# Second-half layer-1 value products split into two 64-row matmul chains, with a two-bank evacuation, inside the next image's head loop

A Trainium2 kernel in Tile, reviewed for correctness before it was run.

## The reference

~~~python
import numpy as np
import jax
import jax.numpy as jnp
def _softmax(x, axis=-1):
    return jax.nn.softmax(x, axis=axis)
def _gelu(x):
    return jax.nn.gelu(x, approximate=True)
def _silu(x):
    return jax.nn.silu(x)
def _sigmoid(x):
    return jax.nn.sigmoid(x)
def _layernorm(x, axis=-1, eps=1e-5):
    m = jnp.mean(x, axis=axis, keepdims=True)
    v = jnp.var(x, axis=axis, keepdims=True)
    return (x - m) / jnp.sqrt(v + eps)
def _scatter_add(tgt, idx, src, axis=0):
    return tgt.at[idx].add(src)
def _segment_sum(src, seg, n):
    return jax.ops.segment_sum(src, seg, n)
kernel_name = 'mk_conv_seq_d2_conv_nchw512_367a32'
def setup_inputs(seed: int = 0):
    np.random.seed(seed)
    _w = jnp.asarray
    def _rec_inputs():
        import jax
        import jax.numpy as jnp
        _gk = jax.random.key(seed)
        x = -0.0002928 + 1 * jax.random.normal(jax.random.fold_in(_gk, 1), (8, 512, 32, 32), jnp.float32)
        return x
    x = _rec_inputs()
    def _L0_conv_setup():
        import jax, jax.numpy as jnp
        import numpy as np
        NHEAD = 8
        GROUPS = 32
        EPS = 1e-05
        def group_norm(x, scale, bias):
            b, c, h, w = x.shape
            xg = x.reshape(b, GROUPS, c // GROUPS, h, w)
            mu = xg.mean(axis=(2, 3, 4), keepdims=True)
            var = xg.var(axis=(2, 3, 4), keepdims=True)
            xg = (xg - mu) * jax.lax.rsqrt(var + EPS)
            return xg.reshape(b, c, h, w) * scale[None, :, None, None] + bias[None, :, None, None]
        key = jax.random.key(seed)
        ks = jax.random.split(key, 3)
        B, C, H, W = (8, 512, 32, 32)
        s = 0.02
        return {'x': jax.random.normal(ks[0], (B, C, H, W), jnp.float32), 'gn1_scale': jnp.ones((C,), jnp.float32), 'gn1_bias': jnp.zeros((C,), jnp.float32), 'w_qkv': jax.random.normal(ks[1], (3 * C, C), jnp.float32) * s, 'b_qkv': jnp.zeros((3 * C,), jnp.float32), 'w_proj': jax.random.normal(ks[2], (C, C), jnp.float32) * s, 'b_proj': jnp.zeros((C,), jnp.float32), 'gn2_scale': jnp.ones((C,), jnp.float32), 'gn2_bias': jnp.zeros((C,), jnp.float32)}
    _L0_conv_all = _L0_conv_setup()
    _L0_conv_in = {k: v for k, v in _L0_conv_all.items() if k in ('gn1_scale', 'gn1_bias', 'w_qkv', 'b_qkv', 'w_proj', 'b_proj', 'gn2_scale', 'gn2_bias', )}
    del _L0_conv_all
    def _L1_conv_setup():
        import jax, jax.numpy as jnp
        import numpy as np
        def _weight_norm(v, g):
            return g[:, None] * v / jnp.linalg.norm(v, axis=1, keepdims=True)
        key = jax.random.key(seed)
        k0, k1, k2 = jax.random.split(key, 3)
        B, C, H, W = (4, 512, 64, 64)
        x = jax.random.normal(k0, (B, C, H, W), dtype=jnp.float32)
        v_qkv = jax.random.normal(k1, (3 * C, C), dtype=jnp.float32) * 0.02
        g_qkv = jnp.ones((3 * C,), dtype=jnp.float32)
        v_out = jax.random.normal(k2, (C, C), dtype=jnp.float32) * 0.02
        g_out = jnp.ones((C,), dtype=jnp.float32)
        return {'x': x, 'v_qkv': v_qkv, 'g_qkv': g_qkv, 'v_out': v_out, 'g_out': g_out}
    _L1_conv_all = _L1_conv_setup()
    _L1_conv_in = {k: v for k, v in _L1_conv_all.items() if k in ('v_qkv', 'g_qkv', 'v_out', 'g_out', )}
    del _L1_conv_all
    return {
        "x": x,
        "L0_conv_gn1_scale": _L0_conv_in["gn1_scale"],
        "L0_conv_gn1_bias": _L0_conv_in["gn1_bias"],
        "L0_conv_w_qkv": _L0_conv_in["w_qkv"],
        "L0_conv_b_qkv": _L0_conv_in["b_qkv"],
        "L0_conv_w_proj": _L0_conv_in["w_proj"],
        "L0_conv_b_proj": _L0_conv_in["b_proj"],
        "L0_conv_gn2_scale": _L0_conv_in["gn2_scale"],
        "L0_conv_gn2_bias": _L0_conv_in["gn2_bias"],
        "L1_conv_v_qkv": _L1_conv_in["v_qkv"],
        "L1_conv_g_qkv": _L1_conv_in["g_qkv"],
        "L1_conv_v_out": _L1_conv_in["v_out"],
        "L1_conv_g_out": _L1_conv_in["g_out"],
    }
def reference(x, L0_conv_gn1_scale, L0_conv_gn1_bias, L0_conv_w_qkv, L0_conv_b_qkv, L0_conv_w_proj, L0_conv_b_proj, L0_conv_gn2_scale, L0_conv_gn2_bias, L1_conv_v_qkv, L1_conv_g_qkv, L1_conv_v_out, L1_conv_g_out):
    import jax
    import jax.numpy as jnp
    def _L0_conv_ref(x, gn1_scale, gn1_bias, w_qkv, b_qkv, w_proj, b_proj, gn2_scale, gn2_bias):
        import jax, jax.numpy as jnp
        import numpy as np
        NHEAD = 8
        GROUPS = 32
        EPS = 1e-05
        def group_norm(x, scale, bias):
            b, c, h, w = x.shape
            xg = x.reshape(b, GROUPS, c // GROUPS, h, w)
            mu = xg.mean(axis=(2, 3, 4), keepdims=True)
            var = xg.var(axis=(2, 3, 4), keepdims=True)
            xg = (xg - mu) * jax.lax.rsqrt(var + EPS)
            return xg.reshape(b, c, h, w) * scale[None, :, None, None] + bias[None, :, None, None]
        b, c, h, w = x.shape
        n = h * w
        ch = c // NHEAD
        hn = group_norm(x, gn1_scale, gn1_bias)
        qkv = jnp.einsum('bchw,oc->bohw', hn, w_qkv) + b_qkv[None, :, None, None]
        qkv = qkv.reshape(b * NHEAD, 3 * ch, n)
        q, k, v = jnp.split(qkv, 3, axis=1)
        scale = ch ** (-0.25)
        wgt = jnp.einsum('bct,bcs->bts', q * scale, k * scale)
        wgt = jax.nn.softmax(wgt, axis=-1)
        a = jnp.einsum('bts,bcs->bct', wgt, v).reshape(b, c, h, w)
        out = jnp.einsum('bchw,oc->bohw', a, w_proj) + b_proj[None, :, None, None]
        out = group_norm(out, gn2_scale, gn2_bias)
        return x + out
    def _L1_conv_ref(x, v_qkv, g_qkv, v_out, g_out):
        import jax, jax.numpy as jnp
        import numpy as np
        def _weight_norm(v, g):
            return g[:, None] * v / jnp.linalg.norm(v, axis=1, keepdims=True)
        B, C, H, W = x.shape
        w_qkv = _weight_norm(v_qkv, g_qkv)
        w_out = _weight_norm(v_out, g_out)
        xt = x.reshape(B, C, H * W)
        qkv = jnp.einsum('oc,bcn->bon', w_qkv, xt)
        rms = jnp.sqrt(jnp.mean(jnp.square(qkv), axis=1, keepdims=True)) + 0.0001
        qkv = qkv / rms
        q, k, v = jnp.split(qkv, 3, axis=1)
        scores = jnp.einsum('bci,bcj->bij', q, k) * C ** (-0.5)
        attn = jax.nn.softmax(scores, axis=-1)
        h = jnp.einsum('bij,bcj->bci', attn, v)
        h = jnp.einsum('oc,bcn->bon', w_out, h).reshape(B, C, H, W)
        return (x + h) * 2.0 ** (-0.5)
    def _gn(v, G=32, eps=1e-5):
        B_, C_, H_, W_ = v.shape
        g = v.reshape(B_, G, C_ // G, H_, W_)
        m = jnp.mean(g, axis=(2, 3, 4), keepdims=True)
        s = jnp.var(g, axis=(2, 3, 4), keepdims=True)
        return ((g - m) / jnp.sqrt(s + eps)).reshape(v.shape)
    def _ln_c(v, eps=1e-6):
        m = jnp.mean(v, axis=1, keepdims=True)
        s = jnp.var(v, axis=1, keepdims=True)
        return (v - m) / jnp.sqrt(s + eps)
    def _ln_t(v, eps=1e-5):
        m = jnp.mean(v, axis=-1, keepdims=True)
        s = jnp.var(v, axis=-1, keepdims=True)
        return (v - m) / jnp.sqrt(s + eps)
    def _to_tokens(v):
        B_, C_, H_, W_ = v.shape
        return v.reshape(B_, C_, H_ * W_).transpose(0, 2, 1)
    def _from_tokens(t, like):
        B_, C_, H_, W_ = like.shape
        return t.transpose(0, 2, 1).reshape(B_, C_, H_, W_)
    x = _L0_conv_ref(x, L0_conv_gn1_scale, L0_conv_gn1_bias, L0_conv_w_qkv, L0_conv_b_qkv, L0_conv_w_proj, L0_conv_b_proj, L0_conv_gn2_scale, L0_conv_gn2_bias)
    x = _L1_conv_ref(x, L1_conv_v_qkv, L1_conv_g_qkv, L1_conv_v_out, L1_conv_g_out)
    return x
_drawn_inputs = setup_inputs
def setup_inputs(seed=0):
    import zlib
    import numpy as np
    out = dict(_drawn_inputs(seed))
    spreads = {'L0_conv_gn1_scale': (1.0, 0.6),
     'L0_conv_gn1_bias': (0.0, 0.1),
     'L0_conv_b_qkv': (0.0, 0.1),
     'L0_conv_b_proj': (0.0, 0.1),
     'L0_conv_gn2_scale': (1.0, 0.2),
     'L0_conv_gn2_bias': (0.0, 0.1),
     'L1_conv_g_qkv': (1.0, 0.2),
     'L1_conv_g_out': (1.0, 0.2)}
    factors = {}
    for name, (base, spread) in spreads.items():
        noise = np.random.default_rng([zlib.crc32(name.encode()), seed]).standard_normal(out[name].shape)
        drawn = base * np.exp(spread * noise) if base else spread * noise
        out[name] = jnp.asarray(drawn.astype(out[name].dtype))
    for name, factor in factors.items():
        out[name] = (out[name] * factor).astype(out[name].dtype)
    return out
~~~

## The kernel before

This version passed the check below.

Parts that the change does not touch are left out, as marked.

~~~python
from contextlib import ExitStack
import concourse.bass as bass
import concourse.tile as tile
from concourse import mybir
from concourse.masks import make_identity
from concourse._compat import with_exitstack
F32 = mybir.dt.float32
I32 = mybir.dt.int32
AF = mybir.ActivationFunctionType
ALU = mybir.AluOpType
AX = mybir.AxisListType
P = 128
PSUM = bass.MemoryType.PSUM
DRAM = bass.MemoryType.DRAM
G1S, G1B, BQ, BK, BV, BP, G2S, G2B, GQKV, GOUT, NCOLS = 0, 4, 8, 12, 16, 20, 24, 28, 32, 44, 48
A11, A12, A22, S1, S2, S3, S4 = range(7)
class InOrder:
    def __init__(self, tc, engine):
        self._pin, self._engine = tc.keep_in_program_order, engine
    def __getattr__(self, name):
        call = getattr(self._engine, name)
        return lambda *args, **kw: self._pin(call(*args, **kw))
class Slots:
    def __init__(self, pool, tag, count):
        self.pool, self.free, self.held = pool, [f"{tag}{k}" for k in range(count)], {}
    def take(self, shape, name):
        t = self.pool.tile(shape, F32, tag=(tag := self.free.pop(0)), name=name)
# ... lines 28 to 49 left out
):
    nc = tc.nc
    B, C, H, W = x.shape
    N = H * W
    NH, D, GROUPS = 8, C // 8, 32
    CI, NT, HN = C // P, N // P, N // 2
    GS = C // GROUPS
    EPS = 1e-5
# ... lines 58 to 61 left out
    const = ctx.enter_context(tc.tile_pool(name="const", bufs=1))
    slots = Slots(ctx.enter_context(tc.tile_pool(name="slots", bufs=1)), "s", 7)
    weights = ctx.enter_context(tc.tile_pool(name="weights", bufs=1))
    pair = ctx.enter_context(tc.tile_pool(name="pair", bufs=2))
    prob = ctx.enter_context(tc.tile_pool(name="prob", bufs=2))
    block = ctx.enter_context(tc.tile_pool(name="block", bufs=2))
    sum_pool = ctx.enter_context(tc.tile_pool(name="sums", bufs=2))
    small = ctx.enter_context(tc.tile_pool(name="small", bufs=3))
    dram = ctx.enter_context(tc.tile_pool(name="dram", bufs=1, space=DRAM))
    ps_s = ctx.enter_context(tc.tile_pool(name="ps_s", bufs=3, space=PSUM))
    ps_m = ctx.enter_context(tc.tile_pool(name="ps_m", bufs=2, space=PSUM))
    PE, VE, AC, PO, SY = (InOrder(tc, e) for e in (nc.tensor, nc.vector, nc.scalar, nc.gpsimd, nc.sync))
    def big(name, lead=CI):
        return slots.take([P, lead, CI * N // lead], name)
    def wide(name):
        return ps_s.tile([P, 2, HN], F32, tag="sc", name=name)
    def bank(name, n=HN):
        return ps_m.tile([P, n], F32, tag="mm", name=name)
    def matmuls(pm, terms):
        for k, (lhsT, rhs) in enumerate(terms):
            PE.matmul(pm, lhsT, rhs, start=(k == 0), stop=(k == len(terms) - 1))
            if k % 2:
                yield
# ... lines 85 to 98 left out
    g_rows = block.tile([4 * CI, P], F32, tag="pb", name="g_rows")
# ... lines 100 to 112 left out
    rows = const.tile([GQKV, P], F32, name="rows")
    def load_vectors():
        for r0, vec in ((G1S, gn1_scale), (G1B, gn1_bias), (BP, b_proj), (G2S, gn2_scale), (G2B, gn2_bias)):
            n = vec.shape[0] // P
            AC.dma_start(out=rows[r0 : r0 + n, :], in_=vec.rearrange("(r p) -> r p", p=P))
        bv = b_qkv.rearrange("(j hh t d) -> t j hh d", hh=2, t=3, d=D)
        for t in range(3):
            for hh in range(2):
                AC.dma_start(out=rows[BQ + 4 * t : BQ + 4 * t + 4, hh * D : (hh + 1) * D], in_=bv[t, :, hh, :])
    ident = const.tile([P, P], F32, name="ident")
    make_identity(nc, ident)
    NG = P // GS
    member = const.tile([P, NG], F32, name="member")
    VE.tensor_reduce(member, ident.rearrange("p (g s) -> p g s", s=GS), AX.X, ALU.add)
    gavg = const.tile([P, NG, GS], F32, name="gavg")
# ... lines 128 to 131 left out
    ones = const.tile([P, P], F32, name="ones")
    VE.memset(ones, 1.0)
    root2 = const.tile([P, P], F32, name="root2")
    VE.memset(root2, 2.0 ** 0.5)
    shift = const.tile([P, 1], F32, name="shift")
    VE.memset(shift, -16.0)
    cols = const.tile([P, NCOLS], F32, name="cols")
    bqs = const.tile([P, CI], F32, name="bqs")
    bpd = const.tile([P, 2], F32, name="bpd")
    bkq = const.tile([P, CI], F32, name="bkq")
    def col(base, i):
        return cols[:, base + i : base + i + 1]
    def rsqrt_steps(r, v, n, name):
        t = small.tile([P, 4 * CI], F32, tag="rs_t", name=f"rs_{name}")[:, :n]
# ... lines 146 to 154 left out
    CH = C // 2
# ... lines 156 to 161 left out
    far = {
        name: dram.tile(shape, F32, tag=f"far_{name}", name=f"far_{name}")
# ... lines 164 to 166 left out
    far["qk0"] = dram.tile([P, 2, CI, P], F32, tag="far_qk0", name="far_qk0")
    far["qk7"] = dram.tile([P, 14, C - P], F32, tag="far_qk7", name="far_qk7")
    near = {}
    far_rinv = dram.tile([NT, P], F32, tag="far_rinv", name="far_rinv")
    def place(name, b):
        tag, shape = places[name]
        near[name] = weights.tile(shape, F32, tag=f"w_{tag}", name=f"{name}_{b}")
# ... lines 174 to 191 left out
    def turn(wrows, dst, k, scale=1.0):
        for half in range(2):
            pt = ps_s.tile([P, 2, CI, P], F32, tag="sc", name=f"wT_{k}_{half}")
            for jj in range(2):
                for ci in range(CI):
                    PE.transpose(pt[:, jj, ci, :], wrows[:, 2 * half + jj, ci * P : (ci + 1) * P], ident)
            o = dst[:, :, 2 * half * P : 2 * (half + 1) * P].rearrange("p ci (jj o) -> p jj ci o", jj=2)
            for jj in range(2):
# ... lines 200 to 205 left out
    class GroupNorm:
        def __init__(self, mv, n, g0, b0, name, bank=bank):
            self.mv, self.n, self.g0, self.b0, self.name, self.bank = mv, n, g0, b0, name, bank
        def new(self, tag):
            return small.tile([P, CI], F32, tag=f"gn_{tag}", name=f"{tag}_{self.name}")[:, : self.n]
        def mean_steps(self):
            mv, n = self.mv, self.n
            pm = self.bank(f"pm_{self.name}")
            PE.matmul(pm[:, :n], gavg, mv[:, :, 0], start=True, stop=True)
            yield
            self.mean, self.d = self.new("mean"), self.new("d")
# ... lines 217 to 222 left out
        def coeff_steps(self):
            n = self.n
            pv = self.bank(f"pv_{self.name}")
            PE.matmul(pv[:, :n], gavg, self.d, start=True, stop=True)
            yield
            ve, self.a, self.c = self.new("ve"), self.new("a"), self.new("c")
# ... lines 229 to 240 left out
    class Norm1:
        def __init__(self, b, xt, bank=bank):
            self.b, self.xt = b, xt
            self.st = small.tile([P, CI, 2, 6], F32, tag="gn_st1", name=f"st1_{b}")
            self.mv = small.tile([P, CI, 2], F32, tag="gn_mv1", name=f"mv1_{b}")
            self.gn = GroupNorm(self.mv, CI, G1S, G1B, f"1_{b}", bank)
        def stats(self, ci, k):
            gn_stats(self.st[:, ci], self.xt[:, ci, :], k)
# ... lines 249 to 260 left out
    RG, TG = 2, 2 * P
    NB = N // P
    STEPS, LAG = CI * NB, 5
    halves = (slice(0, D), slice(D, P))
    def project_qk(b, j, hn):
        qk = pair.tile([P, 2, N], F32, tag="qk", name=f"qk_{b}_{j}")
        kp = qk[:, 1, :].rearrange("p (be m) -> p be m", be=4)
        def pieces():
            for t in (1, 0):
                w = near["qk"][:, t]
                for th in range(2):
                    hs = slice(th * HN, (th + 1) * HN)
                    pm = bank(f"pqk_{b}_{j}_{t}_{th}")
                    run(matmuls(pm, [(w[:, ci, j * P : (j + 1) * P], hn[:, ci, hs]) for ci in range(CI)]))
                    if t == 0:
# ... lines 276 to 285 left out
    def project_rows(b, j, hn, spare):
        qk = pair.tile([P, 2, N], F32, tag="qk", name=f"qk_{b}_{j}")
        kp = qk[:, 1, :].rearrange("p (be m) -> p be m", be=4)
        def pieces():
            for t in (1, 0):
                w = near["qk"][:, t, :, j * P : (j + 1) * P] if b < 2 else near["qk0"][:, t]
                bias = col(BK, j) if t else bqs[:, j : j + 1]
                for th in range(2):
                    hs = slice(th * HN, (th + 1) * HN)
                    pms = [bank(f"pqk_{b}_{j}_{t}_{th}_{r}") for r in range(2)]
                    for ci in range(CI):
                        for r in range(2):
                            PE.matmul(
                                pms[r],
                                w[halves[r], ci, :],
                                hn[halves[r], ci, hs],
                                start=(ci == 0),
                                stop=(ci == CI - 1),
# ... lines 304 to 309 left out
                    AC.activation(to, pms[0], AF.Identity, bias=bias)
                    AC.copy(rest, pms[1])
                    yield [lambda to=to, rest=rest: PO.tensor_add(to, to, rest)], []
        return qk, pieces()
    class Sums:
        def __init__(self, b, hn):
            self.hn, self.t24, self.t3 = hn, place("t24", b), near["v_"].rearrange("p (ci n) -> p ci n", ci=CI)
        def steps(self):
            hn, t24, t3, (up, low) = self.hn, self.t24, self.t3, halves
            t1, t2 = slice(0, HN), slice(HN, N)
            SY.dma_start(out=t3[up], in_=hn[low, :, t2])
# ... lines 321 to 340 left out
        def right(self, half, n, k):
            rows = halves[half]
            if n == 0 or (n, half) in ((1, 0), (3, 1)):
                return self.hn[rows, k, HN:] if n == 0 else self.hn[rows, k, :HN]
            return (self.t24 if n + half == 2 else self.t3)[rows, k]
    def project_seven(b, j, right):
        qk = pair.tile([P, 2, N], F32, tag="qk", name=f"qk_{b}_{j}")
# ... lines 348 to 353 left out
        def add(to, a, b_):
            return lambda: PO.tensor_add(to, a, b_)
        adds = (
            ([add(tmp[1], tmp[1], tmp[0])], []),
# ... lines 358 to 361 left out
        def pieces():
            for n in range(4):
                pms = [bank(f"pq7_{b}_{j}_{n}_{r}") for r in range(2)]
                count, at = (CI, CI * n - 2) if n else (2, 0)
                for k in range(count):
                    for r in range(2):
                        PE.matmul(pms[r], w[halves[r], at + k, :], right(r, n, k), start=(k == 0), stop=(k == count - 1))
                if n == 0:
                    AC.copy(tmp[1], pms[0])
                    AC.copy(tmp[0], pms[1])
                elif n == 1:
                    AC.activation(q1, pms[0], AF.Identity, bias=bqs[:, j : j + 1])
                    AC.copy(k1, turned(pms[1]))
                elif n == 2:
                    AC.copy(q2, pms[0])
                    AC.activation(k2, turned(pms[1]), AF.Identity, bias=bkq[:, j : j + 1])
                else:
                    AC.copy(tmp[0], pms[1])
                    AC.copy(tmp[2], pms[0])
                yield adds[n]
        return qk, pieces()
    def project_v0(b, hn, v):
        for t2 in range(NT // 2):
            pm = wide(f"pv0_{b}_{t2}")
            for k in range(2):
                t = 2 * t2 + k
                run(matmuls(pm[:, k, :], [(hn[:, ci, t * P : (t + 1) * P], near["v"][:, ci, :]) for ci in range(CI)]))
                if k:
                    AC.copy(v[:, 2 * t2 : 2 * t2 + 2, :], pm)
                yield
    def project_v7(b, right, v):
        w = near["v7"]
        def unit(m):
            c = {f"{i + 1}{th + 1}": v[:, m + 4 * th, i * CH : (i + 1) * CH] for i in range(2) for th in range(2)}
            return Seven(
                f"v0_{b}_{m}", CH,
                lambda k, h: w[:, k, h, :], right(slice(m * P, (m + 1) * P)), c, lambda which: None, swap=True,
            ).steps()
        for m in (0, 2):
# ... lines 401 to 405 left out
    class Heads:
# ... lines 407 to 410 left out
        def scores(self, i):
            j, r = divmod(i, NB)
            qk = self.qk[j]
            self.ps = [ps_s.tile([P, N], F32, tag="sc", name=f"s0_{self.b}_{i}_{hh}") for hh in range(2)]
            for c in range(2):
                cs = slice(c * HN, (c + 1) * HN)
                for hh in range(2):
                    PE.matmul(
                        self.ps[hh][:, cs],
                        qk[halves[hh], 0, r * P : (r + 1) * P],
                        qk[halves[hh], 1, cs],
                        start=True,
                        stop=True,
                    )
        def softmax(self, i):
            p = prob.tile([P, 4, 2, N // 4], F32, tag="p", name=f"p0_{self.b}_{i}")
            tot = small.tile([P, 2], F32, tag="tot", name=f"tt0_{self.b}_{i}")
            for hh in range(2):
                ps = self.ps[hh]
                nmax = small.tile([P, 1], F32, tag=f"nmax{hh}", name=f"nm0_{self.b}_{i}_{hh}")
# ... lines 431 to 435 left out
        def turn(self):
# ... lines 437 to 441 left out
            if r == 0:
                self.pT[g] = slots.take([P, RG, 4, 2, NT, 32], f"pT_{self.b}_{g}")
            pb = block.tile([P, 4, 2, N // 4], F32, tag="pb", name=f"pb_{self.b}_{i}")
            VE.transpose(pb, p)
# ... lines 446 to 456 left out
        def values(self, g):
            j, t0 = g // (NB // RG), g % (NB // RG) * TG
            po = bank(f"po0_{self.b}_{g}", TG)
            if self.a is None:
                self.a = big(f"a_{self.b}")
            for s in range(NT):
                for hh in range(2):
                    ch = (2 * j + hh) * D
                    PE.matmul(
                        po[halves[hh], :],
                        self.v[:, s, ch : ch + D],
                        self.pT[g][:, :, :, hh, s, :],
                        start=(s == 0),
                        stop=(s == NT - 1),
                    )
            AC.activation(self.a[:, j, t0 : t0 + TG], po, AF.Identity, bias=col(BV, j))
            slots.give(f"pT_{self.b}_{g}")
            del self.pT[g]
# ... lines 475 to 491 left out
    def project_out_half(b, h, o):
        for j in range(CI):
            for th in range(2):
                pm = bank(f"ph_{b}_{j}_{th}")
                run(matmuls(pm, out_terms(h.a, j, th, range(CI // 2))))
                AC.activation(o[:, j, th * HN : (th + 1) * HN], pm, AF.Identity, bias=col(BP, j))
            yield
    class OutBegun:
        def __init__(self, b, h):
            self.pm = {}
            for j in range(CI - 1):
                self.pm[j] = wide(f"pp_{b}_{j}")
                for th in range(2):
                    for lhsT, rhs in out_terms(h.a, j, th, [CI // 2]):
                        PE.matmul(self.pm[j][:, th, :], lhsT, rhs, start=True, stop=False)
    def finish_last(b, h, xt, o, begun):
        def project_out(j, th, pm):
            terms = out_terms(h.a, j, th, range(CI // 2, CI))
            if j in begun.pm:
                PE.matmul(pm[:, th, :], *terms[1], start=False, stop=True)
            else:
                run(matmuls(pm[:, th, :], terms))
        st = small.tile([P, CI, 2, 6], F32, tag="gn_st2", name=f"st2_{b}")
        mv = small.tile([P, CI, 2], F32, tag="gn_mv2", name=f"mv2_{b}")
# ... lines 516 to 532 left out
    class RightSide:
        def __init__(self, xt, t12, t34):
            self.xt, self.t12, self.t34 = xt, t12, t34
        def sum_steps(self, j, engine=VE):
# ... lines 537 to 541 left out
            else:
# ... lines 543 to 547 left out
                yield
        def sums(self, j):
            run(self.sum_steps(j))
        def columns(self, cols):
# ... lines 552 to 558 left out
    class Seven:
# ... lines 560 to 563 left out
        def product(self, a, b, drain):
# ... lines 565 to 571 left out
            for h in range(2):
                l, r = self.left(a, h), self.right(b, h)
                if self.swap:
                    l, r = r, l
                PE.matmul(pm, l, r, start=(h == 0), stop=(h == 1))
            Seven.drains.append(lambda: drain(pm))
            if not first and not Seven.held:
                Seven.drain()
# ... lines 580 to 589 left out
        def steps(self):
# ... lines 591 to 594 left out
            def c11_first(pm):
                if self.bias:
                    AC.activation(c["11"], pm, AF.Identity, bias=self.bias[0])
                else:
                    AC.copy(c["11"], pm)
            def c22_first(pm):
                if self.bias:
# ... lines 602 to 614 left out
            for a, b, drain in (
                (A11, "B11", c11_first),
                (S2, "T2", lambda pm: add(c["12"], c["11"], pm)),
                (S3, "T3", c22_first),
                (A22, "T4", c21),
# ... lines 620 to 625 left out
    def finish_layer0(b, h, rhs, xt, v0):
        o, w = big(f"o_{b}"), near["proj7"]
        st = small.tile([P, CI, 2, 6], F32, tag="gn_st2", name=f"st2_{b}")
        mv = small.tile([P, CI, 2], F32, tag="gn_mv2", name=f"mv2_{b}")
        norm = GroupNorm(mv, CI, G2S, G2B, f"2_{b}")
        def unit(m):
# ... lines 632 to 634 left out
            return Seven(
                f"o_{b}_{m}", HN,
                lambda k, hh: w[:, k, hh, m * P : (m + 1) * P], rhs.columns(slice(0, HN)), c, lambda which: None,
                bias=(col(BP, m), bpd[:, m : m + 1]),
            ).steps()
# ... lines 640 to 645 left out
        for j in range(CI // 2 + 1, CI):
            rhs.sums(j)
        for m, u in enumerate(units):
            for k in range(6):
# ... lines 650 to 655 left out
        fetch("score", b)
        def products(n):
            for _ in range(n):
                next(v0)
        for j in range(CI):
            VE.bn_aggr(mv[:, j, :], st[:, j])
        Seven.hold()
        products(4)
        Seven.drain(3)
        norm.means()
        products(1)
        Seven.drain(1)
        coeffs = norm.coeff_steps()
        next(coeffs)
        products(3)
        run(coeffs)
        for j in range(CI):
# ... lines 673 to 676 left out
        for j in range(CI):
            (PO if j else VE).tensor_add(xt[:, j, :], xt[:, j, :], o[:, j, :])
        products(2)
        Seven.drain(2)
        products(2)
        Seven.drain(2)
        products(2)
        Seven.drain()
        run(v0)
        slots.give(f"tv_{b + 1}")
        slots.give(f"o_{b}")
    class Layer1:
        def __init__(self, b, xt):
            self.b, self.xt = b, xt
            self.rhs = RightSide(xt, *(block.tile([P, 2, 2, HN], F32, tag="pb", name=f"t{k}_{b}") for k in (12, 34)))
            self.right = self.rhs.columns
            self.e, self.sums = {}, {}
        def project(self, hn_next):
            b, xt = self.b, self.xt
            v = self.v = big(f"v1_{b}", NT)
            xy = prob.tile([P, 2, N], F32, tag="p", name=f"xy_{b}")
            acc, part = xy[:, 0, :], xy[:, 1, :]
            for cj in range(CI):
                py = wide(f"py_{b}_{cj}")
                for th in range(2):
                    hs = slice(th * HN, (th + 1) * HN)
                    run(matmuls(py[:, th, :], [(near["gram"][:, ci, cj * P : (cj + 1) * P], xt[:, ci, hs]) for ci in range(cj + 1)]))
                self.rhs.sums(cj)
                VE.tensor_mul(part if cj else acc, py.rearrange("p a f -> p (a f)"), xt[:, cj, :])
                if cj:
                    VE.tensor_add(acc, acc, part)
            ss = ps_m.tile([P, NT, 2], F32, tag="mm", name=f"ss_{b}")
            rinv = self.rinv = small.tile([P, NT], F32, tag="rinv", name=f"rinv_{b}")
            ms = small.tile([P, NT], F32, tag="ms", name=f"ms_{b}")
            rrow = part
            waiting = []
            def square_sums():
                for t in range(NT):
                    PE.matmul(ss[:, t, :], acc[:, t * P : (t + 1) * P], ones[:, :2], start=True, stop=True)
                VE.tensor_scalar(ms, ss[:, :, 0], 1.0 / (3 * C), 0.0, ALU.mult, ALU.max)
                rsqrt(rinv, ms, NT, f"r_{b}")
                VE.tensor_mul(rinv, rinv, ms)
                VE.tensor_scalar_add(rinv, rinv, 1e-4)
# ... lines 720 to 731 left out
            def score_unit(m):
# ... lines 733 to 741 left out
                return Seven(
                    f"u_{b}_{m}", HN,
                    lambda k, h: w[:, k, h, m * P : (m + 1) * P], self.right(slice(0, HN)), c, last,
                )
            def value_unit(m):
# ... lines 747 to 752 left out
                return Seven(
                    f"v_{b}_{m}", CH,
                    lambda k, h: w[:, k, h, :], self.right(slice(m * P, (m + 1) * P)), c, last, swap=True,
                )
            def sum_u():
                s12 = prob.tile([P, 2, 2, HN], F32, tag="p", name=f"s12_{b}")
                s34 = prob.tile([P, 2, 2, HN], F32, tag="p", name=f"s34_{b}")
                q1, q2 = halves_
                self.s12, self.s34 = s12, s34
                for th in range(2):
                    e[th] = big(f"e_{b}_{th}", NT)
                    self.sums[th] = sum_pool.tile([P, HN], F32, tag="esum", name=f"esum_{b}_{th}")
                VE.tensor_add(s12[:, 0], u[:, :2, q2], u[:, 2:, q2])
# ... lines 766 to 770 left out
                VE.tensor_sub(s34[:, 1], u[:, 2:, q1], s12[:, 1])
            def weight_unit(m):
                def left(k, h):
                    if k in (A11, A12, A22):
                        return u[:, 2 * (k != A11) + h, halves_[k == A22]]
                    return {S1: self.s12[:, 0], S2: self.s12[:, 1], S3: self.s34[:, 0], S4: self.s34[:, 1]}[k][:, h, :]
                c = {f"{th + 1}{i + 1}": e[th][:, m + 4 * i, :] for i in range(2) for th in range(2)}
                def last(which):
                    th, t = int(which[0]) - 1, m + 4 * (int(which[1]) - 1)
                    et, esum = c[which], self.sums[th]
                    AC.activation(et, et, AF.Exp, bias=shift, scale=rinv[:, t : t + 1])
                    done[th].append(et)
                    if len(done[th]) == 2:
                        PO.tensor_add(esum, *done[th])
                    elif len(done[th]) > 2:
                        PO.tensor_add(esum, esum, et)
                return Seven(f"e_{b}_{m}", HN, left, self.right(slice(m * P, (m + 1) * P)), c, last, swap=True)
            done = ([], [])
            for m in range(2):
                for k, _ in enumerate(score_unit(m).steps()):
                    if (m, k) == (0, 2):
                        square_sums()
                        broadcast()
            if b + 1 < B:
                for j in (1, 2):
                    fetch_qk(j, b + 1)
            sums = sum_u()
            for m in range(4):
                for k, _ in enumerate(value_unit(m).steps()):
                    if (m, k) in ((2, 0), (2, 4), (3, 1), (3, 5)):
                        next(sums, None)
            more = iter(())
            if b + 1 < B:
                place("v", b + 1)
                self.next = Sums(b + 1, hn_next)
                more = self.next.steps()
                next(more)
            for m in range(4):
                for _ in weight_unit(m).steps():
                    if m:
                        next(more, None)
            Seven.drain()
            Seven.half = None
            slots.give(f"u_{b}")
        def total(self, th):
            pe = ps_s.tile([P, HN], F32, tag="sc", name=f"pe_{self.b}_{th}")
            PE.matmul(pe, root2, self.sums[th], start=True, stop=True)
            VE.reciprocal(self.sums[th], pe)
        def products(self, th, c, between=None):
            self.po = bank(f"po1_{self.b}_{th}_{c}")
            e = self.e[th]
            terms = [(self.v[:, t, c * P : (c + 1) * P], e[:, t, :]) for t in (0, 4, 1, 5, 2, 6, 7, 3)]
            for k, _ in enumerate(matmuls(self.po, terms)):
                if k == 1 and between:
                    between()
        def keep(self, th, c):
            hs = slice(th * HN, (th + 1) * HN)
            share = near["v#"][:, N : N + HN] if self.b + 1 < B else self.po
            VE.tensor_mul(share, self.po, self.sums[th])
            VE.scalar_tensor_tensor(self.xt[:, c, hs], self.xt[:, c, hs], 2.0 ** -0.5, share, ALU.mult, ALU.add)
            if th == 1:
                SY.dma_start(out=ov[self.b, :, c, :], in_=self.xt[:, c, :])
    place("qk", 0)
    place("v", 0)
    gram = place("gram", 0)
    def turn_w0(t, name):
        turn(w0rows[t], near["v"] if t == 2 else near["qk"][:, t], name, QSCALE0 if t == 0 else 1.0)
    def operands_qk():
        (up, low), q, k = halves, near["qk"][:, 0], near["qk"][:, 1]
        s = big("s_qk", 2 * CI)
        s1, s2 = s[up, :CI, :], s[:, CI:, :]
        s3 = block.tile([P, CI, C], F32, tag="pb", name="s3_qk")[up]
        SY.dma_start(out=far["qk0"], in_=near["qk"][:, :, :, :P])
        SY.dma_start(out=s1, in_=k[low])
        PO.tensor_add(s1, k[up], s1)
        PO.tensor_sub(s2[up], s1, q[up])
        PO.tensor_sub(s3, q[up], k[up])
        SY.dma_start(out=s2[low], in_=s2[up])
        PO.tensor_sub(s2[low], q[low], s2[low])
        for rows, lo, hi, src in (
            (up, 0, 2, s1[:, :2]), (low, 0, 2, s1[:, 2:]), (up, 2, 6, q[up]), (low, 2, 6, k[low]), (up, 6, 10, s2[up]),
            (low, 6, 10, s3), (low, 10, 14, q[low]), (up, 10, 14, s2[low]),
        ):
            SY.dma_start(out=far["qk7"][rows, lo:hi, :], in_=src[:, :, P:])
    def operands(name, w, s7):
        q = [[w[:, 2 * j : 2 * j + 2, i * CH : (i + 1) * CH] for j in range(2)] for i in range(2)]
        op = [s7[i // 4][:, i % 4] for i in range(7)]
        VE.tensor_add(op[S1], q[1][0], q[1][1])
        VE.tensor_sub(op[S2], op[S1], q[0][0])
        VE.tensor_sub(op[S3], q[0][0], q[1][0])
        VE.tensor_sub(op[S4], q[0][1], op[S2])
        for i, part in ((A11, q[0][0]), (A12, q[0][1]), (A22, q[1][1])):
            PO.tensor_copy(op[i], part)
        SY.dma_start(out=far[name][:, :4], in_=s7[0])
        SY.dma_start(out=far[name][:, 4:], in_=s7[1][:, :3])
    pcol = bank("pcol_g", 4 * CI)
    PE.transpose(pcol, g_rows, ident[: 4 * CI, : 4 * CI])
    VE.tensor_copy(cols[:, GQKV:], pcol)
    nrm, ss = (small.tile([P, 4 * CI], F32, tag=f"wn_{k}", name=f"wn_{k}") for k in ("n", "ss"))
    pg = [t for k in range(2) for t in (lambda w: (w[:, 0], w[:, 1]))(wide(f"pG_{k}"))]
    VE.memset(gram, 0.0)
    for lo, hi in ((0, 2), (2, 4), (4, 8), (8, 12), (12, 16)):
        for i in range(lo, hi):
            sq = prob.tile([P, C], F32, tag="p", name=f"w1_{i}")
            AC.activation(sq, wrows[i], AF.Square, accum_out=ss[:, i : i + 1])
        rsqrt(nrm[:, lo:hi], ss[:, lo:hi], hi - lo, f"w1_{lo}")
        VE.tensor_mul(nrm[:, lo:hi], nrm[:, lo:hi], cols[:, GQKV + lo : GQKV + hi])
        for i in range(lo, hi):
            VE.tensor_scalar(wrows[i], wrows[i], nrm[:, i : i + 1], None, ALU.mult)
            for ci in range(CI if i < 3 * CI else 0):
                c0 = ci * P
                PE.matmul(
                    pg[ci][:, c0:], wrows[i][:, c0 : c0 + P], wrows[i][:, c0:], start=(i == 0), stop=(i == 3 * CI - 1)
                )
# ... lines 885 to 889 left out
    norm1.aggregate()
    pcol = bank("pcol", GQKV)
    PE.transpose(pcol, rows, ident[:GQKV, :GQKV])
    coeffs = norm1.gn.all_steps()
    next(coeffs)
# ... lines 895 to 909 left out
    def product(left, right, ci, name):
        pm = bank(f"{name}_{ci}")
        run(matmuls(pm, [(l[:, ci * P : (ci + 1) * P], r) for l, r in zip(left, right)]))
        return pm
# ... lines 914 to 923 left out
    operands("v7", near["v"], [prob.tile([P, 4, 2, CH], F32, tag="p", name=f"v7_{i}") for i in range(2)])
    operands("score", score, [block.tile([P, 4, 2, CH], F32, tag="pb", name=f"score7_{i}") for i in range(2)])
    for ci in range(CI):
        AC.copy(value[:, ci, :], product(wv, [woT[:, o, :] for o in range(CI)], ci, "pB"))
    for name in ("w1_qk", "w1_vo"):
        slots.give(name)
# ... lines 930 to 932 left out
    operands_qk()
    v0_0 = big("v0_0", NT)
    v0 = project_v0(0, x0, v0_0)
    for _ in range(NT // 2):
        next(v0)
    operands("value", value, [prob.tile([P, 4, 2, CH], F32, tag="p", name=f"value7_{i}") for i in range(2)])
# ... lines 939 to 947 left out
    heads, norm1, hn_next = Heads(0, x0, v0_0, qk0), None, None
    fills = [[lambda: next(v0)] for _ in range(CI)]
    laters = [[] for _ in range(CI)]
    heads.scores(0)
    for b in range(B):
        hn, more = heads.hn, b + 1 < B
        todo, due, rest = iter(()), [], []
        for i in range(STEPS):
# ... lines 956 to 964 left out
            if i < CI:
                fill, later = fills[i] + fill, laters[i]
            if r == 0:
                if j + 1 < CI:
                    heads.qk[j + 1], todo = project_seven(b, j + 1, one.next.right) if b else project_rows(
                        b, j + 1, hn, near["v#"]
                    )
                elif more:
                    qk_next, todo = project_rows(b + 1, 0, hn_next, place("spare", b))
                if j + 1 == CI:
                    slots.give(f"hn_{b}")
                    if not more:
                        o_last = big(f"o_{b}")
                        todo = project_out_half(b, heads, o_last)
            later.append(lambda: [f() for f in due])
            if b and more and i in (1, 2, 9, 10):
                later.append(lambda: norm1.apply((1, 2, 9, 10).index(i), PO))
            if not b:
                if i == CI:
                    hn_next = big(f"hn_{b + 1}")
                    norm1 = Norm1(b + 1, hn_next)
                if 0 <= i - CI < CI:
                    later.append(lambda: load_x(b + 1, hn_next, i - CI))
                if 0 <= i - CI - 2 < 2 * CI:
                    later.append(lambda: norm1.stats((i - CI - 2) // 2, i % 2))
                k = i - 3 * CI - 2
                if k == 0:
                    coeffs = norm1.gn.all_steps()
                    early += [norm1.aggregate, lambda: next(coeffs)]
                elif 0 < k < 8:
                    early.append(lambda: next(coeffs, None))
                if 0 <= k - 7 < CI // 2:
                    for ci in range(2):
                        later.append(lambda ci=ci: norm1.apply(2 * (k - 7) + ci, PO))
            if b and i == NB:
                fetch_qk(CI - 1, b)
# ... lines 1001 to 1005 left out
            if more and m >= 0:
# ... lines 1007 to 1009 left out
                if i == STEPS - NB:
                    tv = big(f"tv_{b + 1}").rearrange("p (k i) (h n) -> p k i h n", k=2, h=2)
                    right_v = RightSide(hn_next, tv[:, 0], tv[:, 1])
                    sums_v = (None for ci in range(CI) for _ in right_v.sum_steps(ci, PO))
                later.append(lambda: next(sums_v, None))
            if not more and i == STEPS - 4:
                xt = big(f"x_{b}")
# ... lines 1017 to 1019 left out
        if more:
            v0_next = big(f"v0_{b + 1}", NT)
            v0 = project_v7(b + 1, right_v.columns, v0_next)
            Seven.hold()
# ... lines 1024 to 1027 left out
        if more:
            Seven.drain()
            fetch("proj7", b)
            ta = big(f"ta_{b}").rearrange("p (k i) (h n) -> p k i h n", k=2, h=2)
            rhs = RightSide(heads.a, ta[:, 0], ta[:, 1])
            for j in range(CI // 2 + 1):
                rhs.sums(j)
            for _ in range(10):
                next(v0)
        else:
            fetch("score", b)
            begun = OutBegun(b, heads)
            for ci in (2, 3):
                load_x(b, xt, ci)
        heads.values(STEPS // RG - 1)
        slots.give(f"v0_{b}")
        if more:
            xt = big(f"x_{b}")
            for ci in range(CI):
                load_x(b, xt, ci)
            fetch("gram", b)
            finish_layer0(b, heads, rhs, xt, v0)
        else:
            finish_last(b, heads, xt, o_last, begun)
        fetch("value", b)
        one = Layer1(b, xt)
        one.project(hn_next)
        hn_now, steps = hn_next, iter(())
        def norm_step():
            next(steps, None)
        if b + 2 < B:
            hn_next = big(f"hn_{b + 2}")
            norm1 = Norm1(b + 2, hn_next, lambda name: wide(name)[:, 0])
            for c in range(CI):
                load_x(b + 2, hn_next, c)
            steps = norm1.gn.all_steps()
        for c in range(CI):
            one.products(0, c, norm_step if c == CI - 1 else None)
            if c == 0:
                one.total(0)
            if c == 2 and b + 2 < B:
                for ci in range(CI):
                    for k in range(2):
                        norm1.stats(ci, k)
                norm1.aggregate()
            if c == CI - 1:
                norm_step()
            one.keep(0, c)
            if c == 1:
                one.total(1)
        slots.give(f"e_{b}_0")
        if more:
            one.products(1, 0, norm_step)
            run(steps)
            one.keep(1, 0)
            heads = Heads(b + 1, hn_now, v0_next, qk_next)
            heads.scores(0)
            fills = [[lambda c=c: one.products(1, c)] for c in range(1, CI)] + [[]]
            laters = [[lambda c=c: one.keep(1, c)] for c in range(1, CI)] + [[]]
            def done(b=b):
                for name in (f"v1_{b}", f"e_{b}_1", f"x_{b}"):
                    slots.give(name)
            laters[CI - 2].append(done)
        else:
            for c in range(CI):
                one.products(1, c)
                one.keep(1, c)
_INS = [
    "x",
    "L0_conv_gn1_scale", "L0_conv_gn1_bias", "L0_conv_w_qkv", "L0_conv_b_qkv", "L0_conv_w_proj", "L0_conv_b_proj",
    "L0_conv_gn2_scale", "L0_conv_gn2_bias",
    "L1_conv_v_qkv", "L1_conv_g_qkv", "L1_conv_v_out", "L1_conv_g_out",
]
_OUTS = [((8, 512, 32, 32), "float32")]
def kernel(**inputs):
    import numpy as _np
    import concourse.bacc as _bacc
    import concourse.tile as _tile
    from concourse import mybir as _mybir
    from concourse.bass_utils import run_bass_kernel_spmd as _run
    nc = _bacc.Bacc("TRN2", target_bir_lowering=False, num_devices=1)
    arrays, args = {}, []
    for name in _INS:
        a = _np.ascontiguousarray(inputs[name])
        arrays[f"in_{name}_dram"] = a
        args.append(nc.dram_tensor(f"in_{name}_dram", a.shape, _mybir.dt.from_np(a.dtype), kind="ExternalInput").ap())
    for i, (shape, dtype) in enumerate(_OUTS):
        dt = _mybir.dt.from_np(_np.dtype(dtype))
        args.append(nc.dram_tensor(f"out_{i}_dram", shape, dt, kind="ExternalOutput").ap())
    with _tile.TileContext(nc) as tc:
        attention_blocks_kernel(tc, *args)
    r = _run(nc, [arrays], core_ids=[0])
    got = tuple(r.results[0][f"out_{i}_dram"] for i in range(len(_OUTS)))
    return got[0]
~~~

## The change

The layer-1 products for the second token half, which are interleaved with the next image's head steps, now contract partitions 0–63 and 64–127 in separate chains. Each chain accumulates in its own PSUM bank, so the two row tiles of the PE array can work side by side as they already do in `project_rows`. `keep` recognises the pair, copies one partial sum into the `share` scratch on the Scalar engine, adds the other on the Vector engine, and then normalises and adds the residual as before. Products issued outside the head loop keep the single-bank form.

~~~diff
--- before.py
+++ after.py
@@ -822,12 +822,29 @@
             terms = [(self.v[:, t, c * P : (c + 1) * P], e[:, t, :]) for t in (0, 4, 1, 5, 2, 6, 7, 3)]
             for k, _ in enumerate(matmuls(self.po, terms)):
                 if k == 1 and between:
                     between()
+        def products_rows(self, c):
+            pos = self.po = [bank(f"po1_{self.b}_1_{c}_{r}") for r in range(2)]
+            for t in range(NT):
+                for r in range(2):
+                    rows = halves[r]
+                    PE.matmul(
+                        pos[r],
+                        self.v[rows, t, c * P : (c + 1) * P],
+                        self.e[1][rows, t, :],
+                        start=(t == 0),
+                        stop=(t == NT - 1),
+                    )
         def keep(self, th, c):
             hs = slice(th * HN, (th + 1) * HN)
             share = near["v#"][:, N : N + HN] if self.b + 1 < B else self.po
-            VE.tensor_mul(share, self.po, self.sums[th])
+            po = self.po
+            if isinstance(po, list):
+                AC.copy(share, po[1])
+                VE.tensor_add(share, share, po[0])
+                po = share
+            VE.tensor_mul(share, po, self.sums[th])
             VE.scalar_tensor_tensor(self.xt[:, c, hs], self.xt[:, c, hs], 2.0 ** -0.5, share, ALU.mult, ALU.add)
             if th == 1:
                 SY.dma_start(out=ov[self.b, :, c, :], in_=self.xt[:, c, :])
     place("qk", 0)
@@ -1081,9 +1098,9 @@
             run(steps)
             one.keep(1, 0)
             heads = Heads(b + 1, hn_now, v0_next, qk_next)
             heads.scores(0)
-            fills = [[lambda c=c: one.products(1, c)] for c in range(1, CI)] + [[]]
+            fills = [[lambda c=c: one.products_rows(c)] for c in range(1, CI)] + [[]]
             laters = [[lambda c=c: one.keep(1, c)] for c in range(1, CI)] + [[]]
             def done(b=b):
                 for name in (f"v1_{b}", f"e_{b}_1", f"x_{b}"):
                     slots.give(name)
~~~

## The check

The check is the build for the chip, then a run in the instruction-level simulator with its race detector on. The run must end, and the outputs must be finite and agree with the reference within bounds. The ways it can end:

A. it passes
B. a data race: two accesses to the same memory (SBUF, PSUM or DRAM) that nothing orders, a PSUM bank conflict among them
C. a semaphore race: a wait that different increments can meet, or an increment or clear that is not ordered with a wait and can change what the wait sees
D. deadlock or hang: instructions wait on each other for ever, whether the build finds the cycle, the simulator stops, or the run times out
E. NaN or inf turns up in an output or on the way
F. wrong values: finite, but they differ from the reference by more than the check allows
G. a read of memory that was never written or still holds another tile's data, or an access out of bounds
H. the build refuses the kernel: no space, an operand or instruction that the hardware rules do not allow, or a check of the builder such as low-precision accumulation
I. the chip stops the program with an error

## The review, before the run

**Shapes and operands: safe.**
- `self.v[rows, t, c*P:(c+1)*P]` is [64, 128] and `self.e[1][rows, t, :]` is [64, 512]. Both start at partition 0 or both at 64.
- Each output is [128, 512] fp32, exactly one bank. `project_rows` already issues this form.

**Accumulation: safe.** Each chain runs `start` at t=0 and `stop` at t=7 in its own bank. Neither chain clears the other's bits, and two row tiles never write one bank. The Trainium skill's PSUM page forbids only the shared-bank case.

**Values: safe.**
- The two 64-row partial sums add up to the full contraction. Changing the order of t affects rounding only.
- `keep` adds before it multiplies by `self.sums[1]`.
- `VE.tensor_add(share, share, po[0])` has one PSUM input.

**Python state: safe.**
- The lambdas read `one` before it is rebound after the loop.
- `keep(1, c)` follows `products_rows(c)` within the same step, so `self.po` is the right pair.
- The fills exist only when `more` holds, so `share` is `near["v#"][:, N:N+HN]` and not the list `self.po`.

**Scratch `share`: safe.** The previous `keep` reads it on VE and the new `AC.copy` writes it. Tile sees both accesses and orders them. The same applies to any `project_seven` scratch in that tile.

**PSUM slots: the place that deserves the least trust.** `ps_m` has `bufs=2`, and every `bank()` uses tag "mm".
- Before the change, `products(1, c)` held one bank from its fill until `keep` in `later`. Its only PSUM reader was `VE.tensor_mul`.
- Now `products_rows` holds both banks over that interval. They come free only after `AC.copy(share, po[1])` and `VE.tensor_add(share, share, po[0])`, both in `later`.
- Any other "mm" tile requested between fill and `later` therefore finds no slot.

Candidates in steps 0–2 of an image b ≥ 1:
- `heads.values` needs turned probabilities and trails by `LAG = 5`, so it is probably not due yet.
- Norm-1 statistics for images 2 and later are done in the layer-1 tail with `wide` banks. Only `norm1.apply` on PO falls here.
- `project_seven` is created at `r == 0`, so at step 0. Its four pieces must fit into eight steps, and each takes two banks: `pms = [bank(...) for r in range(2)]`.

The code that advances `todo` is not shown, but three clues place pieces in these steps.
- `fills[i] + fill` allows other fill work after the product in the same step.
- The pair `due, rest` looks like one piece every second step, with its leftover adds in the step between.
- `share` sits in the third 512-column segment of `v#`, as though the first two were already occupied by piece scratch.

With a piece in step 0 or 2, the orders are:
1. PE: `products_rows` fills banks A and B. The piece's first matmul then waits for one of them.
2. AC: the piece's `AC.copy(tmp[1], pms[0])` comes before `AC.copy(share, po[1])`, and it waits for that matmul.
3. Releasing B needs `AC.copy(share, po[1])`. Releasing A needs the VE add, which reads the `share` written by that copy.

`InOrder` pins both engines to program order, so PE waits for AC and AC waits for PE. The old code escaped because `keep` touched PSUM only on VE, so one bank could come free without AC.

If every piece instead precedes the product or starts after step 2, no cycle exists. The pair is then drained before the next request and the kernel should pass.

**Other failure modes.** No new SBUF is allocated, both banks are fully written before being read, and no new semaphore is hand-made.

Chances: A 0.40, B 0.02, C 0.01, D 0.50, E 0.01, F 0.02, G 0.02, H 0.02, I 0.00.

Forecast: D

## The result

The version deadlocked.

~~~text
DeadlockException: Deadlock detected!
Tile pq7_1_1_0_0_2779 (needed by I-2781, InstMatmult from kernel.py::22) is waiting for a slot of tag 'mm' of pool 'ps_m' (bufs=2); all of that tag's slots are held by po1_0_1_1_0_2761, po1_0_1_1_1_2762.
If the tiles on a line above must be live at the same time, raise bufs= for their tag or give some of them another tag.
  line 1134, in kernel: with _tile.TileContext(nc) as tc:
~~~

## The repair

A later version passed the same check. Against the failing version:

~~~diff
--- before.py
+++ after.py
@@ -1093,19 +1093,19 @@
             if c == 1:
                 one.total(1)
         slots.give(f"e_{b}_0")
         if more:
             one.products(1, 0, norm_step)
             run(steps)
             one.keep(1, 0)
             heads = Heads(b + 1, hn_now, v0_next, qk_next)
             heads.scores(0)
-            fills = [[lambda c=c: one.products_rows(c)] for c in range(1, CI)] + [[]]
+            fills = [[lambda c=c: (one.products_rows(c) if c > 1 else one.products(1, c))] for c in range(1, CI)] + [[]]
             laters = [[lambda c=c: one.keep(1, c)] for c in range(1, CI)] + [[]]
             def done(b=b):
                 for name in (f"v1_{b}", f"e_{b}_1", f"x_{b}"):
                     slots.give(name)
             laters[CI - 2].append(done)
         else:
             for c in range(CI):
                 one.products(1, c)
                 one.keep(1, c)
~~~

## Why

**The lines.** `products_rows` takes two banks: `[bank(f"po1_{self.b}_1_{c}_{r}") for r in range(2)]`. Every `bank()` draws tag "mm" of `ps_m`, which has `bufs=2`, so one call takes the whole tag. In `keep`, `po[1]` stays taken until `AC.copy(share, po[1])` has run, and `po[0]` until `VE.tensor_add(share, share, po[0])` has run.

**Code order.** The tile names decode from the format strings.
- Holders: `po1_0_1_1_0` and `po1_0_1_1_1` are layer 1 of image 0, second half, c=1. That is `fills[0]`, run in step 0 of image 1.
- Waiter: `pq7_1_1_0_0` is `project_seven` for image 1, j=1, n=0, r=0. Its generator is made at `r == 0` of that same step.

The numbers 2761 and 2762 are followed by room for 8 × 2 = 16 matmuls, 2763 to 2778. Then come tile 2779, room for the second tile of `pms` at 2780, and the matmul I-2781. This fits one running counter exactly, with nothing between the product and the piece. `keep(1, 1)` therefore comes later in the code. The `kernel.py::22` in the message is only the `InOrder` wrapper.

**The cycle.**
1. On PE, I-2781 waits for an "mm" slot.
2. On AC, the piece's `AC.copy(tmp[1], pms[0])` waits for that matmul chain. `InOrder` pins it ahead of `AC.copy(share, po[1])`.
3. `po[1]` is not freed without that second copy. `po[0]` is not freed without the VE add, which reads the `share` that the copy writes.

**Why the earlier version passed.** `products` held one bank. The piece took the other for r=0, and its r=1 matmul waited. `keep` then read PSUM only through `VE.tensor_mul(share, self.po, self.sums[th])`, which did not need AC to pass the piece. VE reached that line while PE was stopped in the piece, so other VE work ahead of `keep` is not part of the cycle. What is new is both the second bank and the AC link.

**The repair.** `one.products_rows(c) if c > 1 else one.products(1, c)` restores the single-bank form for c=1, the step named in the message. `self.po` is then not a list, so `keep` takes its old VE path and frees the bank without AC. This removes the cycle there; it does not silence a check. `products_rows` and the `isinstance` branch in `keep` are unchanged and still serve c=2 and c=3.

The message's hint to raise `bufs=` has no room. `ps_s` has three slots of [P, 2, 512] fp32, two banks each. Six banks plus two for `ps_m` make all eight.

**Not settled.** The lines that advance the pieces are left out. The repaired version passed with two-bank products in steps 1 and 2, so no piece meets them in the same way there. Whether that comes from the cadence or from the order within the step is not shown. Evacuating both banks on VE alone might also break the cycle; not run.

## On a chip

The build stops, so nothing reaches a chip. If these waits were emitted, a chip would hang as well: the Trainium skill's PSUM page says ScalarE and VectorE queues are strict FIFO and matmuls run in program order, so nothing could step round the cycle. Without the slot wait, the piece's `start=(k == 0)` matmul would overwrite unread partial sums; both statements rest on that page and the code, and neither was run.

## The review in hindsight

The review was right in letter and mechanism. The deciding step was to compare pinned AC order with what frees the banks: "AC: the piece's `AC.copy(tmp[1], pms[0])` comes before `AC.copy(share, po[1])`, and it waits for that matmul." It also saw why the old form escaped: "`keep` touched PSUM only on VE".

One inference does not hold up for both steps. The review read `due, rest` as "one piece every second step" and treated "a piece in step 0 or 2" alike. A piece in step 2 in that same order would close the same cycle with c=3, yet the repaired version keeps `products_rows` for c=3 and passes. Either the cadence or the order within that step differs. The advancing lines are left out, so this could not be read off, and a piece in step 0 was enough for the forecast outcome.

For step 0, `project_seven` is created there and `fills[i] + fill` puts the product ahead of the rest of that step's fill. That a piece also runs in that step, after the product, is shown by the ids in the message and not by the printed code.

## What to carry to other kernels

When a change makes one consumer hold every slot of a PSUM tag, list each other request for that tag between its first write and its last read. For each, check whether the engine that drains the later request is also needed, further down its own pinned order, to free the first tiles. Moving part of an evacuation to another engine can close such a cycle, because the old version may have been safe only through the engine it used. Count the banks before relying on more buffers: here all eight were already assigned.
